# A change to a kernel

A Trainium2 kernel in raw Bass. Each change is traced through the code before it is run; then its result is given, and at the end why.

## The inputs

From the reference program:

~~~python
kernel_name = 'mk_lm_tower_d1_tok_ids256_r4_1c4cf9'
~~~

The reference program's inputs, by name, type and shape:

~~~text
x: int32 [8, 256]
L0_tok_byte_embed: float32 [64, 32]
L0_tok_channel_embed: float32 [4, 32]
L0_tok_start_token: float32 [32]
L0_tok_in_w: float32 [64, 32]
L0_tok_in_b: float32 [64]
L0_tok_conv_w: float32 [6, 64, 64, 3]
L0_tok_conv_b: float32 [6, 64]
L0_tok_pw_w: float32 [6, 64, 64]
L0_tok_pw_b: float32 [6, 64]
L0_tok_out1_w: float32 [64, 64]
L0_tok_out1_b: float32 [64]
L0_tok_out2_w: float32 [64, 64]
L0_tok_out2_b: float32 [64]
L0_attn_Q: float32 [8, 64, 64]
L0_attn_E: float32 [8, 64, 64]
L0_ffn_ln1_w: float32 [64]
L0_ffn_ln2_w: float32 [64]
L0_ffn_wq: float32 [64, 64]
L0_ffn_wk: float32 [32, 64]
L0_ffn_wv: float32 [32, 64]
L0_ffn_wo: float32 [64, 64]
L0_ffn_router_w: float32 [8, 64]
L0_ffn_w1: float32 [8, 170, 64]
L0_ffn_w2: float32 [8, 64, 170]
L0_ffn_w3: float32 [8, 170, 64]
~~~

## The kernel

This version passes the check below. Parts that the changes do not touch are left out, as marked.

~~~python
import concourse.bass as bass
from concourse import mybir
from contextlib import ExitStack
import numpy as np
B, T, C, V, EMB = 8, 256, 64, 64, 32
LAYERS, TAPS, PAD = 6, 3, 64
HEADS = 8
NH, NKV, HD = 4, 2, 16
NE, HID, MAIN = 8, 170, 128
REM = HID - MAIN
PAIRS, TILES, P = 4, 16, 128
RC = 3
CH = NE + RC
ORDER = (8, 0, 1, 2, 9, 3, 4, 5, 10, 6, 7)
PLACE = {j: i for i, j in enumerate(ORDER)}
# ... lines 16 to 21 stand in the diff
    f32, f16, bf16, i32 = mybir.dt.float32, mybir.dt.float16, mybir.dt.bfloat16, mybir.dt.int32
    ALU = mybir.AluOpType
    ACT = mybir.ActivationFunctionType
# ... lines 25 to 27 left out
    with ctx:
        def sb(name, shape, dt=f32):
            return ctx.enter_context(nc.sbuf_tensor(name, shape, dt))
        def sem(name):
            return ctx.enter_context(nc.semaphore(name))
        banks = ctx.enter_context(nc.psum_tensor("bank", [P, 8, 512], f32))
        bank = [banks[:, i, :] for i in range(8)]
        NQ = NBLK - 2
        NW, NX = NQ * C + 2 * P, 4 * (PAD + T)
        early = sb("early", [P, TILES * 6 * P // 2])
        Wq = early[:, 0:NQ * C].rearrange("p (n o) -> p n o", o=C)
        Wb = early[:, NQ * C:NW].rearrange("p (n o) -> p n o", o=P)
# ... lines 40 to 46 stand in the diff
        onehot = sb("onehot", [P, 4, T])
        vcol_i = sb("vcol_i", [P, 1], i32)
        vcol = sb("vcol", [P, 1])
        warm = sb("warm", [P, 1])
        ids = idx[0:B, 0, :]
# ... lines 52 to 56 left out
        identf = sb("identf", [P, P])
        ident16 = sb("ident16", [P, P], f16)
        identb = sb("identb", [P, P], bf16)
# ... lines 60 to 66 stand in the diff
        cen = sb("cen", [P, 2, 4, V])
        sqr = sb("sqr", [P, 2, 4, V])
        ex = sb("ex", [P, 2, 4, V])
# ... lines 70 to 102 left out
        qst = sb("qst", [P, 2, 4, 6, 6, HD], bf16)
        qst_row = qst[:, :, :, :, :, :].rearrange("p a b c d e -> p (a b c d e)")
        selb = qst_row[0:B, 0:4 * P].rearrange("p (a c) -> p a c", c=P)
        idsb = qst_row[0:B, 4 * P:4 * P + T]
        vaug = sb("vaug", [P, TILES, NKV, 32])
# ... lines 108 to 114 stand in the diff
        ym = oT[:, :, :, :].rearrange("p a b c -> p (a b c)").rearrange("p (u a n c) -> p u a n c", u=2, a=2, n=NH)
        cenB = qw[:, 0:2, :].rearrange("p a (b v) -> p (a b) v", v=V)
        sqrB = sb("sqrB", [P, 4, V])
# ... lines 118 to 136 left out
        gate = sb("gate", [P, TILES, NE])
        sil = qT[:, :, 3, :]
        moe = qst[:, :, :, :, :, :].rearrange("p a b c d e -> p (a b c d e)")[:, 0:4 * 2 * NE * C].bitcast(f32) \
# ... lines 140 to 146 stand in the diff
                 "sTs_ready", "turned_ready", "carried_ps", "M_ps", "M_ready", "q_ps", "q_ready", "om_ps",
                 "om_ready", "o_ps", "o_ready", "o_high", "o_low", "e_ps", "h2_ready", "cen3_ready", "var2_ready", "rstd2_ready",
                 "q1_ready", "rinv_ready", "hr_ready", "hsplit_ready", "rq_ready", "v2_ready", "parts0_ready", "copies0_ready", "parts1_ready", "copies1_ready", "trh_ps", "hTs_ready", "qkv_ps", "rope_ready",
                 "parts2_ready", "v_ready", "split_ready", "stk_ps", "stk_ready", "p1_ps", "max_ready", "nms_ready",
                 "nmT_ps", "nmT_ready", "p2_ps", "exp2_ready", "y_ps", "yT_ready", "wo_ps", "x2_ready", "ym_ready",
# ... lines 152 to 155 left out
        S = {n: sem(n) for n in names}
        QKV_BANK = (3, 3, 7, 1)
# ... lines 158 to 162 left out
        ROUTE_BANK = ((1, 0), (1, 0), (2, 256), (2, 288))
        A_BANK, B_BANK, DOWN_BANK, SUM_BANK, LAST_BANK = (0, 4), (3, 5), (6, 1), 2, (0, 7)
# ... lines 165 to 171 left out
        def _(sp):
# ... lines 173 to 186 left out
            sp.dma_start(b2bc[:, :], out2_b[:, :].to_broadcast([P, V])).then_inc(S["ld_tcn1"], 16)
# ... lines 188 to 195 left out
            sp.wait_ge(S["memz"], 3)
# ... lines 197 to 215 left out
            sp.wait_ge(S["bd_zero"], 3)
            for n_ in range(NH):
                c0 = WOH * (n_ // 2) + C * (n_ % 2)
                sp.dma_start(wo_sb[32 * n_:32 * n_ + HD, c0:c0 + C],
                             wo_t[HD * n_:HD * n_ + HD, :]).then_inc(S["ld_ffn"], 16)
# ... lines 221 to 226 left out
        def _(pool):
            n = [0]
            def link(ins):
                n[0] += 1
                ins.then_inc(S["gchain"], 1)
                pool.wait_ge(S["gchain"], n[0])
            made = [0]
            def const(ins):
                made[0] += 1
                ins.then_inc(S["consts"], 1)
                pool.wait_ge(S["consts"], made[0])
            nc.gpsimd.iota(vcol_i[0:64, :], [[0, 1]], base=0, channel_multiplier=1).then_inc(S["bd_zero"], 1)
            link(nc.gpsimd.iota(vcol_i[64:P, :], [[0, 1]], base=0, channel_multiplier=1))
            pool.wait_ge(S["bd_zero"], 1)
            const(nc.gpsimd.tensor_copy(vcol[:, :], vcol_i[:, :]))
            link(nc.gpsimd.memset(selb[:, :, :], 0.0))
            for half in range(2):
                q = slice(64 * half, 64 * half + 64)
                nc.gpsimd.affine_select(out=selb[:, :, q], in_=selb[:, :, q], compare_op=ALU.not_equal, fill=1.0,
                                        base=-4 * half, pattern=[[-1, PAIRS], [0, 64]], channel_multiplier=1) \
                    .then_inc(S["selb_ready"], 1)
            pool.wait_ge(S["selb_ready"], 2)
            pool.wait_ge(S["embc_ready"], 1)
            nc.gpsimd.memset(w1s[:, NE:CH, :], 0.0).then_inc(S["memz"], 1)
            nc.gpsimd.memset(w3s[:, NE:CH, :], 0.0).then_inc(S["memz"], 1)
            nc.gpsimd.memset(w2x[:, :, :], 0.0).then_inc(S["memz"], 1)
            pool.wait_ge(S["memz"], 3)
# ... lines 254 to 256 left out
            for half in range(2):
                sums = wo_sb[:, WOH * half + 2 * C:WOH * half + WOH]
                nc.gpsimd.affine_select(out=sums, in_=sums, compare_op=ALU.not_equal, fill=1.0, base=-HD - 64 * half,
                                        pattern=[[-32, 2]], channel_multiplier=1).then_inc(S["bd_zero"], 1)
                pool.wait_ge(S["bd_zero"], 2 + half)
            link(nc.gpsimd.memset(identf[:, :], 0.0))
            link(nc.gpsimd.affine_select(out=identf[:, :], in_=identf[:, :], compare_op=ALU.not_equal, fill=1.0,
                                         base=0, pattern=[[-1, P]], channel_multiplier=1))
            const(nc.gpsimd.tensor_copy(ident16[:, :], identf[:, :]))
            const(nc.gpsimd.tensor_copy(identb[:, :], identf[:, :]))
            link(nc.gpsimd.memset(trimul[:, :], 1.0))
            for half in range(2):
                q = slice(64 * half, 64 * half + 64)
                const(nc.gpsimd.affine_select(out=trimul[q, :], in_=trimul[q, :], compare_op=ALU.is_ge, fill=0.0, base=0,
                                        pattern=[[1, 64]], channel_multiplier=-1))
            const(nc.gpsimd.memset(neghalf[:, :], -0.5))
            pool.wait_ge(S["onehot_ready"], PAIRS)
            for m in (mask_t, mask_s):
                link(nc.gpsimd.memset(m[:, :, :], 0.0))
# ... lines 276 to 286 stand in the diff
                                    base=0, pattern=[[1, NE], [-1, NE]], channel_multiplier=0))
            def split(dst, src, ready):
                link(nc.gpsimd.tensor_copy(dst[:, :, 0, :], src))
                nc.gpsimd.tensor_tensor(dst[:, :, 1, :], src, dst[:, :, 0, :], ALU.subtract).then_inc(S[ready], 1)
            def inverse_root(dst, src, p, before, ready):
                g4 = slice(4 * p, 4 * p + 4)
# ... lines 293 to 298 stand in the diff
                pool.wait_ge(S["s_ready"], p + 1)
                if p >= 2:
                    pool.wait_ge(S["M_ps"], p - 1)
                split(shl[:, p % 2, :, :, :], s2[:, p % 2, :, 0, :], "shl_ready")
            def first_h(p):
                g4 = slice(4 * p, 4 * p + 4)
                pool.wait_ge(S["ln_ready"], 1)
                nc.gpsimd.tensor_tensor(h[:, g4, :], L[:, g4, :], stat[:, 1, g4].unsqueeze(2)
                                        .to_broadcast([P, 4, V]), ALU.subtract).then_inc(S["h_ready"], 1)
            def variance2_root(p):
                inverse_root(12, 11, p, "var2_ready", "rstd2_ready")
            def last_roots():
                g4 = slice(TILES - 4, TILES)
                pool.wait_ge(S["var2_ready"], PAIRS)
                nc.gpsimd.tensor_tensor(stat[:, 13:15, g4], stat[:, 11:13, g4],
                                        neghalf[:, 0:4].unsqueeze(1).to_broadcast([P, 2, 4]), ALU.pow) \
# ... lines 315 to 329 left out
            def head_sum(b):
                pool.wait_ge(S["ym_ready"], 2 * b + 2)
                m = ym[:, b % 2, :, :, :]
                link(nc.gpsimd.tensor_tensor(m[:, :, 0:2, :], m[:, :, 0:2, :], m[:, :, 2:4, :], ALU.add))
                link(nc.gpsimd.tensor_tensor(m[:, :, 0, :], m[:, :, 0, :], m[:, :, 1, :], ALU.add))
                nc.gpsimd.tensor_tensor(x2[:, 2 * b:2 * b + 2, :], m[:, :, 0, :], xf[:, 2 * b:2 * b + 2, :],
                                        ALU.add).then_inc(S["x2_ready"], 1)
                pool.wait_ge(S["x2_ready"], b + 1)
            def both_rows(p):
                g4 = slice(4 * p, 4 * p + 4)
                nc.gpsimd.tensor_tensor(hx[:, g4, :], h[:, g4, :], x2[:, g4, :], ALU.add).then_inc(S["hx_ready"], 1)
# ... lines 341 to 351 left out
            def last_rotary():
                pool.wait_ge(S["rq_ready"], 1)
                qk = rq[:, :, 0:96]
                for d in range(2):
                    def half(ap, k):
                        return ap.rearrange("p a (n two e) -> p a n two e", two=2, e=8)[:, :, :, k, :]
                    link(nc.gpsimd.tensor_tensor(half(rot[:, :, :], d), half(qk, 1 - d), half(sin4[:, :, :], d),
                                                 ALU.mult))
                link(nc.gpsimd.tensor_tensor(rope[:, :, :], qk, cos4[:, :, :], ALU.mult))
                link(nc.gpsimd.tensor_tensor(rope[:, :, :], rope[:, :, :], rot[:, :, :], ALU.add))
                nc.gpsimd.tensor_scalar(vaug[:, TILES - 4:TILES, :, 0:HD],
                                        rq[:, :, 96:128].rearrange("p a (n e) -> p a n e", e=HD), 1.0 / FFN_SCALE,
                                        None, ALU.mult).then_inc(S["v2_ready"], 1)
                pool.wait_ge(S["v2_ready"], 1)
            first_parts = [0]
            def pair_parts(p):
# ... lines 368 to 378 left out
                r6 = rope[:, :, :].rearrange("p a (n e) -> p a n e", e=HD)
                t6 = rot[:, :, :].rearrange("p a (n e) -> p a n e", e=HD)
                d_ = qst[:, p % 2, :, :, :, :]
                q_, k_ = slice(0, 4), slice(4, 6)
                step(nc.gpsimd.tensor_copy(d_[:, :, :, 0, :], r6))
                step(nc.gpsimd.tensor_tensor(t6, r6, d_[:, :, :, 0, :], ALU.subtract))
                step(nc.gpsimd.tensor_copy(d_[:, :, q_, 3, :], t6[:, :, q_, :]))
                step(nc.gpsimd.tensor_copy(d_[:, :, k_, 1, :], t6[:, :, k_, :]))
                step(nc.gpsimd.tensor_tensor(d_[:, :, q_, 5, :], t6[:, :, q_, :], d_[:, :, q_, 3, :], ALU.subtract))
                step(nc.gpsimd.tensor_tensor(d_[:, :, k_, 2, :], t6[:, :, k_, :], d_[:, :, k_, 1, :], ALU.subtract))
            def pair_copies(p):
                d_ = qst[:, p % 2, :, :, :, :]
                q_, k_ = slice(0, 4), slice(4, 6)
                for i, (heads, dst, src) in enumerate(((q_, 1, 0), (q_, 2, 0), (q_, 4, 3), (k_, 3, 0), (k_, 5, 0),
                                                       (k_, 4, 1))):
                    nc.gpsimd.tensor_copy(d_[:, :, heads, dst, :], d_[:, :, heads, src, :]) \
# ... lines 395 to 401 left out
            for g in range(TILES):
                p, s = g // 4, g % 4
                if g:
                    low_rows(g - 1)
                if s == 0 and p + 1 < PAIRS:
                    first_split(p + 1)
                if s == 0 and p >= 2:
                    second_split(p - 2)
                if g == 4:
                    first_h(0)
                if s == 1 and p:
# ... lines 413 to 433 left out
            for b in range(3, B):
                if b in RMS_ROWS:
                    third_split(RMS_ROWS[b])
                if b in RMS_SQUARE and b < B - 1:
# ... lines 438 to 441 left out
            for u in range(PAIRS * CH):
# ... lines 443 to 447 left out
                if u == 10:
                    head_sum(B - 1)
# ... lines 450 to 456 left out
        def _(act):
# ... lines 458 to 479 left out
            act.wait_ge(S["consts"], 1)
            nc.scalar.activation(warm[:, :], vcol[:, :], ACT.Gelu)
            for p in range(PAIRS):
                act.wait_ge(S["emb_ps"], p + 1)
                nc.scalar.copy(Xp[:, p, PAD + 1:PAD + T], bank[p][:, 1:T]).then_inc(S["x0_ready"], 1)
            act.wait_ge(S["ld_tcn0"], 64)
            def high_parts(l):
                if l == 0:
                    act.wait_ge(S["ld_lns"], 64)
                    nc.scalar.mul(lns[:, :], lns[:, :], FFN_SCALE).then_inc(S["lns_ready"], 1)
                    act.wait_ge(S["ld_attn"], 48)
                    nc.scalar.mul(qwh[:, 0, :, :], qw[:, :, :], ATT_SCALE).then_inc(S["high_cast"], 1)
                    nc.scalar.mul(ewx[:, 0, :, :], ew[:, :, :], ATT_SCALE).then_inc(S["high_cast"], 1)
                elif l in (1, 2):
                    act.wait_ge(S["lns_ready"], 1)
                    act.wait_ge(S[("ld_w1", "ld_w3")[l - 1]], 96)
                    nc.scalar.mul((w1h, w3h)[l - 1][:, 0, :, :], (w1s, w3s)[l - 1][:, :, :], lns[:, 1:2]) \
                        .then_inc(S["high_cast"], 1)
                elif l == 3:
                    act.wait_ge(S["ld_w2"], 64)
                    for dst, src in ((w2h, w2s), (w2xh, w2x)):
                        nc.scalar.mul(dst[:, 0, :, :], src, FFN_SCALE).then_inc(S["high_cast"], 1)
                elif l == 4:
                    act.wait_ge(S["ld_ffn"], 12 * 16)
                    nc.scalar.mul(qkvh[:, 0, :], qkvw[:, :], lns[:, 0:1]).then_inc(S["high_cast"], 1)
                    nc.scalar.mul(rwh[:, 0, :], rw[:, :], lns[:, 1:2]).then_inc(S["high_cast"], 1)
# ... lines 506 to 523 left out
            def turned_rows(p):
                act.wait_ge(S["tr32_ps"], p + 1)
                nc.scalar.copy(sTd[:, p % 2, :], bank[0][:, :]).then_inc(S["turned_ready"], 1)
            def sixteen_turned(p):
                act.wait_ge(S["tr16_ps"], p + 1)
                nc.scalar.copy(sTs[:, 4 * p:4 * p + 4, :].rearrange("p a b -> p (a b)"),
                               bank[1][:, 0:256].bitcast(f16)).then_inc(S["sTs_ready"], 1)
            def outer_out(p):
                act.wait_ge(S["M_ps"], p + 1)
                nc.scalar.copy(Ms[:, p % 2, :, :, :].rearrange("p b k j -> p (b k j)"), bank[1][:, 0:384]) \
                    .then_inc(S["M_ready"], 1)
            def q_out(p, a):
                act.wait_ge(S["q_ps"], 4 * p + a + 1)
# ... lines 537 to 540 left out
                nc.scalar.mul(qT[:, p % 2, a, :], bank[QUERY_BANK[p][a]][:, :], 1.0 / ATT_SCALE) \
                    .then_inc(S["q_ready"], 1)
            def o_out(g):
# ... lines 544 to 546 left out
                nc.scalar.mul(oT[:, g % 2, :, :].rearrange("p a (cc t) -> p cc a t", cc=2),
# ... lines 548 to 552 left out
                nc.scalar.copy(oTx[:, g % 2, 0, :, :], oT[:, g % 2, :, :]).then_inc(S["o_high"], 1)
            def h_rows(p):
                act.wait_ge(S["trh_ps"], p + 1)
                nc.scalar.copy(hTs[:, 4 * p:4 * p + 4, :].rearrange("p a b -> p (a b)"),
# ... lines 557 to 563 stand in the diff
                q_, k_ = slice(0, 4), slice(4, 6)
                for heads, dst, src, parts in ((q_, 1, 0, 1), (q_, 2, 0, 1), (k_, 3, 0, 1), (k_, 5, 0, 1), (q_, 4, 3, 2),
                                               (k_, 4, 1, 3)):
                    act.wait_ge(S["parts0_ready"], parts)
                    nc.scalar.copy(d_[:, :, heads, dst, :], d_[:, :, heads, src, :]).then_inc(S["copies0_ready"], 1)
# ... lines 569 to 605 left out
            def probs(b, u):
                act.wait_ge(S["p2_ps"], 3 * b + u + 1)
# ... lines 608 to 611 left out
            def y_rows(b):
# ... lines 613 to 615 left out
                nc.scalar.copy(yT[:, b % 2, :], bank[7][:, 0:T]).then_inc(S["yT_ready"], 1)
            def f_rows(p, b_):
                act.wait_ge(S["trf_ps"], p + 1)
                nc.scalar.copy(fTs[:, 4 * p:4 * p + 4, :].rearrange("p a b -> p (a b)"),
# ... lines 620 to 624 left out
            def last_pair_rows():
                act.wait_ge(S["qkv_ps"], PAIRS)
                nc.scalar.copy(rq[:, :, :].rearrange("p a c -> p (a c)"), bank[QKV_BANK[3]][:, :]) \
                    .then_inc(S["rq_ready"], 1)
            def second_copies():
                d_ = qst[:, 1, :, :, :, :]
                q_, k_ = slice(0, 4), slice(4, 6)
                for heads, dst, src, parts in ((q_, 1, 0, 1), (q_, 2, 0, 1), (k_, 3, 0, 1), (k_, 5, 0, 1), (q_, 4, 3, 3),
# ... lines 633 to 640 stand in the diff
                if b == 2:
                    h_rows(3)
                if (b, 0) in STACK_B:
# ... lines 644 to 646 left out
                for u in range(3):
# ... lines 648 to 651 left out
                        stacked(STACK_B[b, 1])
                    probs(b, u)
                    if u == 0 and b == 2:
# ... lines 655 to 660 stand in the diff
            probs(B - 1, 2)
            router_exp(0)
            router_exp(1)
            def high_part(u):
# ... lines 665 to 668 left out
                nc.scalar.copy(hhx[:, i, 0, :], hh[:, u % RING, :]).then_inc(S["hi_ready"], 1)
            for u in range(PAIRS * CH):
                if u == 1:
                    y_rows(B - 1)
# ... lines 673 to 688 left out
        def _(dve):
            n = [0]
            def link(ins):
                n[0] += 1
                ins.then_inc(S["vchain"], 1)
                dve.wait_ge(S["vchain"], n[0])
# ... lines 695 to 702 left out
            link(V_.tensor_scalar(embc[0:EMB, :, :], embp[0:EMB, 0:V].unsqueeze(1).to_broadcast([EMB, 2, V]),
                                  embp[0:EMB, 2 * V:2 * V + 1], None, ALU.add))
            link(V_.tensor_copy(inw2[:, :, :], embp[:, V:2 * V].unsqueeze(1).to_broadcast([EMB + 1, 2, C])))
            V_.tensor_tensor(startc[0:EMB, :], embp[0:EMB, 2 * V + 1:2 * V + 2], embp[0:EMB, 2 * V:2 * V + 1],
                             ALU.add).then_inc(S["embc_ready"], 1)
            dve.wait_ge(S["table_ps"], 1)
            link(V_.tensor_copy(table[0:64, 0:64], bank[4][0:64, 0:64]))
            link(V_.tensor_copy(Xp[:, :, PAD:PAD + 1], bank[4][:, 64:65].unsqueeze(1).to_broadcast([P, 4, 1])))
            V_.tensor_copy(table[64:P, 64:P], bank[4][64:P, 0:64]).then_inc(S["table_ready"], 1)
            dve.wait_ge(S["consts"], 1)
# ... lines 713 to 717 left out
            def residual(l, s):
# ... lines 719 to 721 left out
                V_.tensor_tensor(x_, x_, hid2[:, 2 * s:2 * s + 2, :], ALU.add).then_inc(S["x_ready"], 1)
# ... lines 723 to 739 left out
            def up_low(i):
                dve.wait_ge(S["lns_ready"], 1)
                dve.wait_ge(S["high_cast"], 3 + i)
                dst, src = ((w1h, w1s), (w3h, w3s))[i]
                low(dst[:, 0, :, :], dst[:, 1, :, :], src[:, :, :], lns[:, 1:2]).then_inc(S["wlow_ready"], 1)
                dve.wait_ge(S["wlow_ready"], i + 1)
            def down_low():
                for i, (dst, src) in enumerate(((w2h, w2s), (w2xh, w2x))):
                    dve.wait_ge(S["high_cast"], 5 + i)
                    low(dst[:, 0, :, :], dst[:, 1, :, :], src, FFN_SCALE).then_inc(S["w2_cast"], 1)
# ... lines 750 to 800 left out
            def ln0_c(p):
                g4 = slice(4 * p, 4 * p + 4)
                dve.wait_ge(S["rstd_ready"], p + 1)
                if p >= 2:
                    dve.wait_ge(S["shl_ready"], max(p - 2, 1))
# ... lines 806 to 817 left out
            def ln2_a(p):
# ... lines 819 to 821 left out
                V_.tensor_tensor(h[:, g4, :], h[:, g4, :], bank[2][:, 0:256].rearrange("p (a c) -> p a c", a=4),
                                 ALU.add).then_inc(S["h2_ready"], 1)
# ... lines 824 to 867 left out
            def rotary(p):
# ... lines 869 to 871 left out
                src = bank[QKV_BANK[p]][:, :].rearrange("p (a c) -> p a c", a=4)
# ... lines 873 to 878 left out
                dve.wait_ge(S["consts"], 10)
# ... lines 880 to 882 left out
                V_.tensor_tensor(rope[:, :, :], qk, rot[:, :, :], ALU.add).then_inc(S["v_ready"], 1)
                dve.wait_ge(S["v_ready"], p + 1)
            def exact_parts():
                r6 = rope[:, :, :].rearrange("p a (n e) -> p a n e", e=HD)
                t6 = rot[:, :, :].rearrange("p a (n e) -> p a n e", e=HD)
                d_ = qst[:, 0, :, :, :, :]
                V_.tensor_copy(d_[:, :, :, 0, :], r6).then_inc(S["parts0_ready"], 1)
                dve.wait_ge(S["parts0_ready"], 1)
                link(V_.tensor_tensor(t6, r6, d_[:, :, :, 0, :], ALU.subtract))
                V_.tensor_copy(d_[:, :, 0:4, 3, :], t6[:, :, 0:4, :]).then_inc(S["parts0_ready"], 1)
                V_.tensor_copy(d_[:, :, 4:6, 1, :], t6[:, :, 4:6, :]).then_inc(S["parts0_ready"], 1)
# ... lines 894 to 896 left out
                V_.tensor_tensor(d_[:, :, 4:6, 2, :], t6[:, :, 4:6, :], d_[:, :, 4:6, 1, :], ALU.subtract) \
# ... lines 898 to 918 left out
            dve.wait_ge(S["consts"], 6)
            for g in range(TILES):
# ... lines 921 to 932 left out
                if g == 6:
                    link(V_.memset(nms[:, :, :, :], 0.0))
# ... lines 935 to 950 left out
            def row_max(b):
                for u in range(3):
                    dve.wait_ge(S["p1_ps"], 3 * b + u + 1)
                    g, h0, nh = (2 * b, 0, 4) if u == 0 else (2 * b + 1, 2 * (u - 1), 2)
                    V_.tensor_reduce(nmx[:, g, h0:h0 + nh],
                                     bank[4 - (3 * b + u) % 2][:, :].rearrange("p (n s) -> p n s", n=nh),
# ... lines 957 to 975 stand in the diff
                    dve.wait_ge(S["x2_ready"], b - 1)
                for half, b_ in enumerate((2, 7)):
# ... lines 978 to 981 left out
                    V_.tensor_tensor(ym[:, b % 2, :, heads, :], tiles[:, :, 0:2 * C].rearrange("p a (n c) -> p a n c", n=2),
                                     r_.unsqueeze(3).to_broadcast([P, 2, 2, C]), ALU.mult) \
                        .then_inc(S["ym_ready"], 1)
            def rms_square(p):
                g4 = slice(4 * p, 4 * p + 4)
                dve.wait_ge(S["x2_ready"], 2 * p + 2)
                link(V_.tensor_tensor(sqr[:, p % 2, :, :], x2[:, g4, :], x2[:, g4, :], ALU.mult))
                link(V_.tensor_reduce(stat[:, 10, g4], sqr[:, p % 2, :, :], AX, ALU.add))
                V_.tensor_scalar(stat[:, 7, g4], stat[:, 10, g4], 1.0 / C, 1e-6, ALU.mult, ALU.add) \
                    .then_inc(S["ss_ready"], 1)
            def rms_rows(p):
# ... lines 993 to 996 left out
                V_.tensor_tensor(s2[:, p % 2, :, 0, :], x2[:, g4, :], bc4(stat[:, 8, g4]), ALU.mult) \
                    .then_inc(S["fs_ready"], 1)
            def b8(ap):
                return ap.unsqueeze(2).to_broadcast([P, 4, NE])
# ... lines 1001 to 1004 left out
            def router_in(p):
# ... lines 1006 to 1008 left out
                b_, c_ = ROUTE_BANK[p]
                ps = bank[b_][:, c_:c_ + 4 * NE].rearrange("p (a e) -> p a e", a=4)
                link(V_.tensor_reduce(stat[:, 10, g4], ps, AX, ALU.max))
                V_.tensor_tensor(l_, ps, b8(stat[:, 10, g4]), ALU.subtract).then_inc(S["rexp_in"], 1)
            def ranks(p):
                dve.wait_ge(S["rexp_ready"], p + 1)
                if p == 0:
                    dve.wait_ge(S["yT_ready"], B)
                    dve.wait_ge(S["ym_ready"], TILES)
                e_i = lg[:, p, :, :].unsqueeze(3).to_broadcast([P, 4, NE, NE])
                e_j = lP.unsqueeze(2).to_broadcast([P, 4, NE, NE])
                low = lowidx[:, :, :].unsqueeze(1).to_broadcast([P, 4, NE, NE])
                link(V_.tensor_copy(lP, lg[:, p, :, :]))
                link(V_.tensor_tensor(gt[:, :, :, :], e_j, e_i, ALU.is_gt))
                link(V_.tensor_tensor(geP, e_j, e_i, ALU.is_ge))
                link(V_.tensor_tensor(geP, geP, low, ALU.mult))
            def ranks_end(p):
                g4 = slice(4 * p, 4 * p + 4)
                link(V_.tensor_tensor(geP, geP, gt[:, :, :, :], ALU.max))
                link(V_.tensor_reduce(gate[:, g4, :], geP, AX, ALU.add))
            def gates(p):
                g4 = slice(4 * p, 4 * p + 4)
                link(V_.scalar_tensor_tensor(gate[:, g4, :], gate[:, g4, :], 1.5, lP, ALU.is_lt, ALU.mult))
                link(V_.tensor_reduce(sumP, lP, AX, ALU.add))
                link(V_.tensor_reduce(stat[:, 9, g4], gate[:, g4, :], AX, ALU.add))
                link(V_.scalar_tensor_tensor(stat[:, 9, g4], sumP, 1e-9, stat[:, 9, g4], ALU.mult, ALU.add))
                link(V_.reciprocal(recP, stat[:, 9, g4]))
                V_.scalar_tensor_tensor(gate[:, g4, :], gate[:, g4, :], 1.0 / (HH_SCALE * FFN_SCALE),
                                        b8(recP), ALU.mult, ALU.mult) \
                    .then_inc(S["gate_ready"], 1)
                dve.wait_ge(S["gate_ready"], p + 1)
# ... lines 1040 to 1046 stand in the diff
                    row_max(b + 1)
                if b == 0:
                    rotary(2)
                if b in RMS_ROWS:
                    rms_rows(RMS_ROWS[b])
                if b == 7:
                    router_rows(1, 1)
# ... lines 1054 to 1061 stand in the diff
                    last_rows()
                if b in RMS_SQUARE:
                    rms_square(RMS_SQUARE[b])
            def weights_of(n_, k, tt):
                return gate[:, 4 * n_ + tt.start:4 * n_ + tt.stop, 2 * k:2 * k + 2].unsqueeze(3) \
                    .to_broadcast([P, tt.stop - tt.start, 2, C])
            def downs(b_, tt):
                return bank[b_][:, :].rearrange("p (t e c) -> p t e c", t=4, e=2)[:, tt, :, :]
            def mix(n_, k, b_, tt=slice(0, 4)):
# ... lines 1071 to 1073 left out
                V_.tensor_tensor(moe[:, k, tt, :, :], downs(b_, tt), weights_of(n_, k, tt), ALU.mult) \
                    .then_inc(S["mix_ready"], 1)
            def mix_add(n_, k):
                tt, b_ = slice(0, 4), DOWN_BANK[1]
                dve.wait_ge(S["w2_ps"], 16 * n_ + 4 * k + 4)
                link(V_.tensor_tensor(downs(b_, tt), downs(b_, tt), weights_of(n_, k, tt), ALU.mult))
                dve.wait_ge(S["mix_ready"], 2 * n_ + k // 2 + 1)
                V_.tensor_tensor(moe[:, k - 1, :, :, :], downs(b_, tt), moe[:, k - 1, :, :, :], ALU.add) \
                    .then_inc(S["added"], 1)
            def result(n_):
# ... lines 1084 to 1086 left out
                V_.tensor_tensor(fin[:, g4, :], bank[SUM_BANK][:, 0:256].rearrange("p (t c) -> p t c", c=C),
                                 hx[:, g4, :], ALU.add).then_inc(S["fin_ready"], 2)
            def last_odd():
                d_ = downs(DOWN_BANK[1], slice(0, 4))
                dve.wait_ge(S["w2_ps"], 16 * PAIRS - 8)
                V_.tensor_tensor(d_, d_, weights_of(PAIRS - 1, 1, slice(0, 4)), ALU.mult).then_inc(S["odd_mixed"], 1)
            def last_rows_in():
                d_, g4 = downs(DOWN_BANK[1], slice(0, 4)), slice(TILES - 4, TILES)
                dve.wait_ge(S["odd_mixed"], 1)
                dve.wait_ge(S["mix_ready"], 2 * PAIRS - 1)
                link(V_.tensor_tensor(d_, d_, moe[:, 0, :, :, :], ALU.add))
                dve.wait_ge(S["hx_ready"], PAIRS)
                link(V_.tensor_tensor(fin[:, g4, :], d_[:, :, 0, :], hx[:, g4, :], ALU.add))
                V_.tensor_tensor(fin[:, g4, :], d_[:, :, 1, :], fin[:, g4, :], ALU.add).then_inc(S["last_acc"], 4)
            def add_expert(k, e, t_, b_):
                g, n_ = TILES - 4 + t_, 2 * k + e
                return V_.scalar_tensor_tensor(fin[:, g, :], downs(b_, slice(t_, t_ + 1))[:, 0, e, :],
                                               gate[:, g, n_:n_ + 1], fin[:, g, :], ALU.mult, ALU.add)
# ... lines 1105 to 1112 left out
            def last_result(i):
                first, second = 2 * i, 2 * i + 1
                dve.wait_ge(S["w2_ps"], 16 * PAIRS - 2 + 2 * i)
                dve.wait_ge(S["last_acc"], 12)
                add_expert(3, 0, first, LAST_BANK[i]).then_inc(S["last_odd"], 1)
                add_expert(3, 0, second, LAST_BANK[i]).then_inc(S["last_odd"], 1)
                dve.wait_ge(S["last_odd"], 3 * i + 1)
                add_expert(3, 1, first, LAST_BANK[i]).then_inc(S["last_odd"], 1)
                dve.wait_ge(S["last_odd"], 3 * i + 3)
                add_expert(3, 1, second, LAST_BANK[i]).then_inc(S["fin_ready"], 1)
            for u in range(PAIRS * CH):
# ... lines 1124 to 1130 left out
                V_.scalar_tensor_tensor(hh[:, u % RING, :], bank[B_BANK[u % 2]][:, :], HH_SCALE / FFN_SCALE,
                                        sil[:, u % 2, :], ALU.mult, ALU.mult).then_inc(S["hh_ready"], 1)
# ... lines 1133 to 1165 left out
        def _(pe):
            def mm(out_, l_, r_, a, z, skip=False):
                return nc.tensor.matmul(out_, l_, r_, start=a, stop=z, skip_group_check=skip)
# ... lines 1169 to 1179 left out
            pe.wait_ge(S["embc_ready"], 1)
            mm(bank[4][:, 0:64], embc[:, :, :].rearrange("p a b -> p (a b)"), embp[:, V:2 * V], True, True)
            mm(bank[4][:, 64:65], inw2[:, :, :].rearrange("p a b -> p (a b)"), startc[:, :], True, True) \
                .then_inc(S["table_ps"], 1)
            keep_busy(4, 5)
            pe.wait_ge(S["table_ready"], 1)
            for p in range(PAIRS):
                pe.wait_ge(S["onehot_ready"], p + 1)
                mm(bank[p][:, 1:T], table[:, :], onehot[:, p, 1:T], True, True).then_inc(S["emb_ps"], 1)
# ... lines 1189 to 1245 left out
            def prep(p):
                pe.wait_ge(S["s_ready"], p + 1)
                pe.wait_ge(S["consts"], 3)
# ... lines 1249 to 1258 left out
                pe.wait_ge(S["shl_ready" if p else "shl0_ready"], max(p, 1))
# ... lines 1260 to 1275 left out
            def query(p, a):
# ... lines 1277 to 1297 left out
                r.then_inc(S["q_ps"], 1)
# ... lines 1299 to 1312 left out
            def carried(g, phase):
# ... lines 1314 to 1322 left out
                for x, rows_ in enumerate((lo_, hi_)):
# ... lines 1324 to 1327 left out
                    first = phase == 0
# ... lines 1329 to 1345 left out
            def project(g):
# ... lines 1347 to 1351 left out
                for a in range(4):
                    for n, (x_, w_) in enumerate(((0, 0), (0, 1), (1, 0))):
                        r = mm(bank[2][:, 64 * (g % 4):64 * (g % 4) + 64], oTx[:, g % 2, x_, a, :], ewx[:, w_, a, :],
# ... lines 1355 to 1365 left out
            def qkv(p):
# ... lines 1367 to 1369 left out
                for a in range(4):
                    for w in range(2):
                        r = mm(bank[QKV_BANK[p]][:, P * a:P * a + P], hTs[:, 4 * p + a, :], qkvh[:, w, :],
# ... lines 1373 to 1395 left out
            def scores_for_max(b, u):
                pe.wait_ge(S["stk_ready"], 2 * b + (1 if u == 0 else 2))
                U = 3 * b + u
                if U == 0:
                    pe.wait_ge(S["consts"], 11)
# ... lines 1401 to 1404 left out
                    pe.wait_ge(S["max_ready"], U - 1)
                o = bank[4 - U % 2]
# ... lines 1407 to 1419 stand in the diff
                pe.wait_ge(S["nms_ready"], b + 1)
                if b:
                    pe.wait_ge(S["nmT_ready"], b)
                if b == 0:
                    pe.wait_ge(S["stk_ready"], 3)
                for a in range(2):
                    r = nc.tensor.transpose(bank[0][:, 64 * a:64 * a + 64].bitcast(bf16), nms[:, b % 2, a, :],
                                            identb[:, :])
                r.then_inc(S["nmT_ps"], 1)
            def scores_shifted(b, u):
                pe.wait_ge(S["nmT_ready"], b + 1)
                U = 3 * b + u
                if U == 0:
                    pe.wait_ge(S["om_ready"], TILES)
                if U == 1:
                    pe.wait_ge(S["o_ready"], TILES)
                if U >= 2:
                    pe.wait_ge(S["exp2_ready"], U - 1)
                o = bank[5 + U % 2]
                if u < 2:
# ... lines 1440 to 1454 stand in the diff
                pe.wait_ge(S["exp2_ready"], 3 * b + 3)
                if b < 6:
# ... lines 1457 to 1464 left out
                for n_ in range(NH):
                    o = bank[7][32 * n_:32 * n_ + 32, 0:T]
                    c0 = T * (n_ % 2)
                    mm(o, vaug[:, 2 * b, n_ // 2, :], pT[:, b % 2, n_ // 2, c0:c0 + T], True, False)
                    r = mm(bank[7][32 * n_:32 * n_ + 32, P:T], vaug[:, 2 * b + 1, n_ // 2, :],
                           pT[:, b % 2, 2, P * n_:P * n_ + P], False, True)
                r.then_inc(S["y_ps"], 1)
            def out_rows(b):
# ... lines 1473 to 1478 left out
                for a in range(2):
                    for rows_, c0, b_ in ((lo_, 0, 2), (hi_, WOH, 7)):
                        r = mm(bank[b_][:, WOH * a:WOH * a + WOH], yT[rows_, b % 2, P * a:P * a + P],
# ... lines 1482 to 1498 left out
            def routed(p, b_):
                pe.wait_ge(S["fTs_ready"], p + 1)
                c_ = ROUTE_BANK[p][1]
                for a in range(4):
                    for w in range(2):
                        r = mm(bank[b_][:, c_ + NE * a:c_ + NE * a + NE], fTs[:, 4 * p + a, :], rwh[:, w, :], w == 0,
# ... lines 1505 to 1592 left out
            def down(n_, k, t_):
# ... lines 1594 to 1599 left out
                if v == 0:
                    pe.wait_ge(S["exp2_ready"], 3 * B)
# ... lines 1602 to 1650 left out
            for u in range(PAIRS * CH):
# ... lines 1652 to 1655 left out
                for w_, banks_, read, done in ((w1h, A_BANK, "sil_ready", "a_ps"), (w3h, B_BANK, "hh_ready", "b_ps")):
                    if u == 0:
                        pe.wait_ge(S["wlow_ready"], 2)
                        pe.wait_ge(S["nmT_ready" if w_ is w1h else "max_ready"], B if w_ is w1h else 3 * B)
                    if u == 1 and w_ is w3h:
                        pe.wait_ge(S["exp2_ready"], 3 * B - 1)
# ... lines 1662 to 1755 left out
~~~

## The check

Each version is built for the chip and then run in the instruction-level simulator with its race detector on. The run must end, and the outputs must be finite and agree with the reference within bounds. A version can fail by a data race, a semaphore race, a deadlock, NaN or inf, wrong values, a read of memory that it has not written, or a refusal by the build. The simulator fills memory that was never written with NaN and refuses most reads of bytes that still belong to an earlier tile.

## Change 1, to the kernel above

~~~diff
--- before.py
+++ after.py
@@ -16,6 +16,8 @@
 FREED = (1, 0, 0, 1, 2, 1, 2, 2, 3, 3, 3)
 FILLED = (3, 6, 8, 11)
 NEG = -1e30
+ROW_M = 6 * HD
+K_ROWS = ROW_M + 3 * NH
 ATT_SCALE, FFN_SCALE, HH_SCALE = 64.0, 16.0, 4.0
 def tower(nc, x, tcn_w, tcn_b, out2_b, emb, in_b, attn_q, attn_e, qkv_w, wo_t, ln1, ln2, router,
           w1m, w1r, w3m, w3r, w2m, w2r, cos_t, sin_t, out):
@@ -40,7 +42,7 @@
         Xp = early[:, NW:NW + NX].rearrange("p (b t) -> p b t", b=4)
         hid1 = early[:, NW + NX:NW + NX + 1024].rearrange("p (a c) -> p a c", a=PAIRS)
         hid2 = early[:, NW + NX + 1024:NW + NX + 2048].rearrange("p (a c) -> p a c", a=PAIRS)
-        qkT = early[0:96, 0:TILES * 6 * P // 2].bitcast(bf16).rearrange("p (g n t) -> p g n t", n=6, t=P)
+        qkT = early[:, 0:TILES * 6 * P // 2].bitcast(bf16).rearrange("p (g n t) -> p g n t", n=6, t=P)
         bt = sb("bt", [P, 2 * LAYERS + 1])
         b2bc = sb("b2bc", [P, V])
         idx = sb("idx", [P, 4, T], i32)
@@ -60,7 +62,7 @@
         trimul = sb("trimul", [P, 64])
         mask_t = sb("mask_t", [P, 4, P], bf16)
         mask_s = sb("mask_s", [P, 4, P], bf16)
-        selh = sb("selh", [P, NH, P], bf16)
+        headsel = sb("headsel", [P, 4])
         neghalf = sb("neghalf", [P, 4])
         L = sb("L", [P, TILES, V])
         h = sb("h", [P, TILES, V])
@@ -108,7 +110,6 @@
         nmx = sb("nmx", [P, TILES, NH])
         nmr = sb("nmr", [P, 2, 2, NH])
         nms = ex[:, 0, :, :].rearrange("p a b -> p (a b)").bitcast(bf16).rearrange("p (x a c) -> p x a c", x=2, a=2)
-        nmT = sb("nmT", [P, 2, 2, P], bf16)
         pT = qT[:, :, 0:3, :]
         rec = sb("rec", [P, TILES, NH])
         yT = sb("yT", [P, 2, T])
@@ -140,7 +141,7 @@
             .rearrange("p (k t e c) -> p k t e c", k=NE // 2, t=4, e=2)
         fin = L
         names = ["ld_tok", "ld_emb", "ld_tcn0", "ld_tcn1", "ld_lns", "ld_attn", "ld_ffn", "ld_w1", "ld_w3", "ld_w2", "stored", "wlow_ready", "high_cast", "lns_ready",
-                 "gchain", "consts", "memz", "bd_zero", "vchain", "embc_ready", "table_ps", "table_ready",
+                 "gchain", "consts", "memz", "bd_zero", "ones_ready", "vchain", "embc_ready", "table_ps", "table_ready",
                  "pads_ready", "ids_ready", "ids_ps", "selb_ready", "x0_ready", "onehot_ready", "emb_ps", "x_ready", "conv_ps", "hid_ready", "out_gelu", "pw_ps", "pw_gelu",
                  "out1_ps", "logits_ps", "logits_read", "lsub_ready", "exp_ready", "lsum_ready", "ln_ready",
                  "var_ready", "rstd_ready", "s_ready", "shl0_ready", "shl_ready", "h_ready", "tr32_ps", "tr16_ps",
@@ -276,11 +277,18 @@
             for m, sgn in ((mask_t, -1), (mask_s, 1)):
                 const(nc.gpsimd.affine_select(out=m[:, :, :], in_=m[:, :, :], compare_op=ALU.is_ge, fill=NEG, base=0,
                                               pattern=[[0, NH], [sgn, P]], channel_multiplier=-sgn))
-            link(nc.gpsimd.memset(selh[:, :, :], 1.0))
-            link(nc.gpsimd.affine_select(out=selh[:, :, :], in_=selh[:, :, :], compare_op=ALU.is_ge, fill=0.0, base=0,
-                                         pattern=[[-3, NH], [0, P]], channel_multiplier=1))
-            const(nc.gpsimd.affine_select(out=selh[:, :, :], in_=selh[:, :, :], compare_op=ALU.is_ge, fill=0.0, base=2,
-                                    pattern=[[3, NH], [0, P]], channel_multiplier=-1))
+            def row_select(col, first, fill):
+                c_ = headsel[:, col:col + 1]
+                link(nc.gpsimd.affine_select(out=c_, in_=c_, compare_op=ALU.is_ge, fill=fill, base=-first,
+                                             pattern=[[0, 1]], channel_multiplier=1))
+            link(nc.gpsimd.memset(headsel[:, 0:3], 0.0))
+            link(nc.gpsimd.memset(headsel[:, 1:2], 1.0))
+            row_select(0, ROW_M + 6, 1.0)
+            row_select(1, ROW_M + 6, 0.0)
+            row_select(2, ROW_M + 9, 1.0)
+            row_select(2, ROW_M + 6, 0.0)
+            row_select(2, ROW_M + 3, 1.0)
+            const(nc.gpsimd.tensor_scalar(headsel[:, 3:4], headsel[:, 2:3], -1.0, 1.0, ALU.mult, ALU.add))
             const(nc.gpsimd.memset(vaug[:, :, :, :], 1.0))
             link(nc.gpsimd.memset(lowidx[:, :, :], 1.0))
             const(nc.gpsimd.affine_select(out=lowidx[:, :, :], in_=lowidx[:, :, :], compare_op=ALU.is_gt, fill=0.0,
@@ -293,6 +301,15 @@
                 pool.wait_ge(S[before], p + 1)
                 nc.gpsimd.tensor_tensor(stat[:, dst, g4], stat[:, src, g4], neghalf[:, 0:4], ALU.pow) \
                     .then_inc(S[ready], 1)
+            def key_ones(i):
+                g4 = slice(4 * i, 4 * i + 4)
+                if i == 0:
+                    pool.wait_ge(S["shl_ready"], 1)
+                    pool.wait_ge(S["q_ps"], 1)
+                for kv in range(NKV):
+                    nc.gpsimd.tensor_copy(qkT[ROW_M:K_ROWS, g4, NH + kv, :], headsel[ROW_M:K_ROWS, kv:kv + 1].unsqueeze(2)
+                                          .to_broadcast([K_ROWS - ROW_M, 4, P])).then_inc(S["ones_ready"], 1)
+                    pool.wait_ge(S["ones_ready"], 2 * i + kv + 1)
             def variance_root(p):
                 inverse_root(4, 3, p, "var_ready", "rstd_ready")
             def first_split(p):
@@ -557,7 +574,7 @@
                                bank[QKV_BANK[p]][:, 0:256].bitcast(f16)).then_inc(S["hTs_ready"], 1)
             def stacked(g):
                 act.wait_ge(S["stk_ps"], g + 1)
-                nc.scalar.copy(qkT[:, g, :, :].rearrange("p a b -> p (a b)"),
+                nc.scalar.copy(qkT[0:96, g, :, :].rearrange("p a b -> p (a b)"),
                                bank[stack_bank(g)][0:96, 0:384].bitcast(bf16)).then_inc(S["stk_ready"], 1)
             def first_copies():
                 d_ = qst[:, 0, :, :, :, :]
@@ -633,8 +650,17 @@
                                                (k_, 4, 1, 4)):
                     act.wait_ge(S["parts1_ready"], parts)
                     nc.scalar.copy(d_[:, :, heads, dst, :], d_[:, :, heads, src, :]).then_inc(S["copies1_ready"], 1)
+            def max_out(b):
+                act.wait_ge(S["nmT_ps"], b + 1)
+                src = bank[0][ROW_M:K_ROWS, 0:P].bitcast(bf16).rearrange("p (a t) -> p a t", a=2).unsqueeze(2) \
+                    .to_broadcast([K_ROWS - ROW_M, 2, 2, P])
+                for odd in range(2):
+                    r = nc.scalar.mul(qkT[ROW_M:K_ROWS, 2 * b:2 * b + 2, odd:NH:2, :], src,
+                                      headsel[ROW_M:K_ROWS, 2 + odd:3 + odd])
+                r.then_inc(S["nmT_ready"], 1)
             h_rows(2)
             second_copies()
+            max_out(0)
             for b in range(B - 1):
                 if b >= 1:
                     y_rows(b - 1)
@@ -655,6 +681,7 @@
                         last_pair_rows()
                 if (b, 2) in STACK_B:
                     stacked(STACK_B[b, 2])
+                max_out(b + 1)
             probs(B - 1, 0)
             y_rows(B - 2)
             probs(B - 1, 1)
@@ -957,19 +984,13 @@
                                      AX, ALU.max, negate=True).then_inc(S["max_ready"], 1)
                 dve.wait_ge(S["max_ready"], 3 * b + 3)
                 src, r_ = nmx[:, 2 * b:2 * b + 2, :], nmr[:, b % 2, :, :]
-                d_ = nms[:, b % 2, :, 0:3 * NH].rearrange("p a (n k) -> p a n k", k=3)
+                d_ = nms[:, b % 2, :, ROW_M:K_ROWS].rearrange("p a (n k) -> p a n k", k=3)
                 if b >= 2:
                     dve.wait_ge(S["nmT_ps"], b - 1)
                 link(V_.tensor_copy(d_[:, :, :, 0], src))
                 link(V_.tensor_tensor(r_, src, d_[:, :, :, 0], ALU.subtract))
                 link(V_.tensor_copy(d_[:, :, :, 1], r_))
                 V_.tensor_tensor(d_[:, :, :, 2], r_, d_[:, :, :, 1], ALU.subtract).then_inc(S["nms_ready"], 1)
-            def max_out(b):
-                dve.wait_ge(S["nmT_ps"], b + 1)
-                if b >= 2:
-                    dve.wait_ge(S["p2_ps"], 3 * b - 3)
-                V_.tensor_copy(nmT[:, b % 2, :, :].rearrange("p a b -> p (a b)"),
-                               bank[0][:, 0:P].bitcast(bf16)).then_inc(S["nmT_ready"], 1)
             def shares(b):
                 dve.wait_ge(S["wo_ps"], b + 1)
                 if b >= 2:
@@ -1040,7 +1061,6 @@
             row_max(0)
             ln2_a(3)
             last_centre()
-            max_out(0)
             last_bases()
             for b in range(B):
                 if b + 1 < B:
@@ -1054,8 +1074,6 @@
                     router_in(1)
                 if b >= 1:
                     shares(b - 1)
-                if b + 1 < B:
-                    max_out(b + 1)
                 if b == 6:
                     router_in(0)
                 if b == 1:
@@ -1407,13 +1425,13 @@
                 if u == 0:
                     mm(o[:, :], identb[:, :], mask_t[:, :, :].rearrange("p a b -> p (a b)"), True, False)
                     for n_ in range(NH):
-                        r = mm(o[:, P * n_:P * n_ + P], qkT[:, 2 * b, n_, :], qkT[:, 2 * b, NH + n_ // 2, :],
+                        r = mm(o[:, P * n_:P * n_ + P], qkT[0:96, 2 * b, n_, :], qkT[0:96, 2 * b, NH + n_ // 2, :],
                                False, n_ == NH - 1)
                 else:
                     for i in range(2):
                         n_ = 2 * (u - 1) + i
                         mm(o[:, T * i:T * i + T].rearrange("p (a s) -> p a s", a=2),
-                           qkT[:, 2 * b + 1, n_, :], qkT[:, 2 * b:2 * b + 2, NH + n_ // 2, :], True, False)
+                           qkT[0:96, 2 * b + 1, n_, :], qkT[0:96, 2 * b:2 * b + 2, NH + n_ // 2, :], True, False)
                         r = mm(o[:, T * i + P:T * i + T], identb[:, :], mask_t[:, 0, :], False, True)
                 r.then_inc(S["p1_ps"], 1)
             def max_rows(b):
@@ -1440,15 +1458,14 @@
                     for i in range(2):
                         n_ = 2 * u + i
                         ov_ = o[:, T * i:T * i + T].rearrange("p (a s) -> p a s", a=2)
-                        mm(ov_, qkT[:, 2 * b, NH + n_ // 2, :], qkT[:, 2 * b:2 * b + 2, n_, :], True, False)
-                        mm(ov_, selh[:, n_, :], nmT[:, b % 2, :, :], False, False)
+                        mm(ov_, qkT[0:K_ROWS, 2 * b, NH + n_ // 2, :], qkT[0:K_ROWS, 2 * b:2 * b + 2, n_, :], True,
+                           False)
                         r = mm(o[:, T * i:T * i + P], identb[:, :], mask_s[:, 0, :], False, True)
                 else:
                     mm(o[:, :], identb[:, :], mask_s[:, :, :].rearrange("p a b -> p (a b)"), True, False)
                     for n_ in range(NH):
                         ov_ = o[:, P * n_:P * n_ + P]
-                        mm(ov_, selh[:, n_, :], nmT[:, b % 2, 1, :], False, False)
-                        r = mm(ov_, qkT[:, 2 * b + 1, NH + n_ // 2, :], qkT[:, 2 * b + 1, n_, :],
+                        r = mm(ov_, qkT[0:K_ROWS, 2 * b + 1, NH + n_ // 2, :], qkT[0:K_ROWS, 2 * b + 1, n_, :],
                                False, n_ == NH - 1)
                 r.then_inc(S["p2_ps"], 1)
             def values(b):
~~~

### Trace

1. The hunks, in order.
 - Constants: `ROW_M` = 6·16 = 96, `K_ROWS` = 96 + 12 = 108.
 - `qkT` becomes a view of all 128 partitions of `early`, no longer 96.
 - `selh` is dropped for `headsel` [128, 4] f32; `nmT` is dropped; semaphore `ones_ready` is added.
 - Pool builds `headsel` through `row_select`.
 - Pool gains `def key_ones(i)`, which writes `qkT[96:108, g4, 4:6, :]` and increments `ones_ready`.
 - ACT `stacked` is limited to `qkT[0:96, ...]`.
 - ACT gains `max_out`, with calls `max_out(0)` and `max_out(b + 1)`; it reads bank 0 and writes query slots 0..3 of qkT rows 96..107.
 - DVE `row_max` writes `nms` columns 96..107; DVE `max_out` and its two calls go.
 - PE `scores_for_max` reads rows 0:96; `scores_shifted` reads rows 0:108 and loses its `selh` matmuls.

2. `headsel` values. `affine_select` keeps the input where p − first ≥ 0 and fills elsewhere. Column 0 starts at 0 and rows below 102 become 1, so rows 96..101 hold 1. Column 1 starts at 1 and rows below 102 become 0, so rows 102..107 hold 1. Column 2: rows below 105 become 1, then below 102 become 0, then below 99 become 1; within the range, 96..98 and 102..104 hold 1. Column 3 is 1 − column 2, giving 99..101 and 105..107. These are the three parts of the even and odd heads. Each step is a `link` or `const`, which waits for the previous Pool instruction.

3. Is the `consts` count disturbed? One `const` is removed and one added. The order is vcol 1, ident16 2, identb 3, trimul 4 and 5, neghalf 6, masks 7 and 8, headsel 9, vaug 10, lowidx 11. The visible waits of 10 and 11 keep their meaning.

4. Does ACT read `headsel` before it is written? `max_out` waits `nmT_ps` ≥ 1. PE reaches that increment after `scores_for_max(0, 0)`, whose scores `row_max(0)` needs, and there `pe.wait_ge(S["consts"], 11)` stands. The chain Pool to PE to ACT covers the read.

5. The transposed rows. `d_ = nms[:, b % 2, :, ROW_M:K_ROWS]` has 12 columns, split as 4 heads × 3 parts. `link(V_.memset(nms..., 0.0))` clears the other columns. The transpose of 128 columns puts the parts on partitions 96..107 of bank 0, tokens a·128 + t. ACT reads `bank[0][96:108, 0:128].bitcast(bf16)`, 256 bf16, as (2, 128), broadcast over two heads. The output `qkT[96:108, 2b:2b+2, odd:4:2, :]` has shape 12 × 2 × 2 × 128. Shapes agree. A narrow dtype in PSUM is only read here, which the Trainium skill's PSUM page permits for ScalarE at element alignment.

6. Is bank 0 overwritten before ACT has read it? `max_rows(b)` still waits `nmT_ready` ≥ b, and the increment sits on the second of ACT's two copies. The skill describes ScalarE as a strict FIFO queue, and the increment fires on completion of that second copy. For b = 1 the wait is 1, met by `max_out(0)`. For b = 7 it is 7. The order is kept.

7. Does the lost DVE wait `p2_ps ≥ 3b − 3` open a hazard? It protected the two-slot `nmT`. Query rows in qkT have a separate place for each g, so b = 0 writes g 0 and 1, b = 3 writes 6 and 7, b = 7 writes 14 and 15. No slot is reused.

8. Could ACT block itself? `max_out(0)` needs `nmT_ps` 1, for which PE needs `stk_ready` 3, so `stacked(0..2)` must precede it on ACT. Those calls are in left-out lines. In the loop, `max_out(b + 1)` follows `probs(b, 2)`, and `probs(b + 1, 0)` follows it; `scores_shifted(b + 1, ...)` waits `nmT_ready` ≥ b + 2, which this supplies. Nothing printed shows a cycle.

9. The contraction of `scores_shifted`. For b = 0, u = 0, n_ = 0: `mm(ov_, qkT[0:K_ROWS, 0, 4, :], qkT[0:K_ROWS, 0:2, 0, :], True, False)`. Rows 96..107 of the right operand come from `max_out(0)`. Rows 96..107 of the left operand, slot NH + 0, must be 1 on 96..101 and 0 on 102..107. Who writes them?
 - `stacked` stops at row 96.
 - `max_out` covers `odd:NH:2`, slots 0 to 3 only.
 - `key_ones` has the right copy, from `headsel` columns 0 and 1.

10. Who calls `key_ones`? The diff adds its `def` and no other line with that name. The left-out lines belong to the earlier version too, where the name did not exist, so a call there could not have worked. The printed Pool loop `for g in range(TILES)` shows `low_rows`, `first_split`, `second_split`, `first_h`, and no added line. Likewise no `wait_ge` on `ones_ready` exists outside `key_ones` itself. The function is never run, so key slots 4 and 5 on rows 96..107 never receive the selector.

11. What lies there? qkT covers all 6144 f32 columns of `early`. One g takes 384 f32 columns; slots 4 and 5 of g = 0 are columns 256..383, the same bytes as `Wq` blocks 4 and 5, if NQ is at least 6. Those rows hold TCN weights in f32, read now as bf16. Every second bf16 is the low half of an f32 mantissa, with near-random exponent bits; about 1 in 256 has exponent 0xFF, which is inf or NaN. The slot 4 left operand of b = 0 has 12 × 64 = 768 such halves, so about three are expected, and many others are enormous. The exact contents depend on left-out loads.

12. Consequence. Products of such values with the query rows (zeros included: inf · 0 is NaN) enter the shifted scores. Even with finite bits, the row maximum is not subtracted but multiplied by huge numbers, so the exponential overflows or gives nonsense. Later g slots fall on `Xp`, `hid1` and `hid2`, or past them: if 64·NQ + 3584 is below 6144, the last tiles are never-written NaN bytes, reached only at the late b.

13. Weighing. The `headsel` maths, the moved `nms` columns and the bank 0 handshake hold. The missing call to `key_ones` is certain on every schedule, and its first reader is `scores_shifted(0, 0)`. Because that read meets f32 weight bits as bf16, non-finite scores or an overflowing exponential are expected at b = 0, ahead of any never-written bytes. Finite wrong values, or a report of an unwritten read, are the lesser alternatives. The forecast is failure with NaN or inf.

Verdict before the run: it produces NaN or inf (chance of passing: 3 in 100).

### Result

The version produced NaN or inf.

~~~text
NonfiniteError: early has 3 nan elements, 0.021701388888888888%
~~~

## Trying a fix

Step 10 found it. The 13,824 elements implied by 3 NaN at 0.0217 % are 108 × 128, exactly one left operand of `scores_shifted`. The repair is to run `key_ones` for all four groups on Pool and make PE wait on `ones_ready` before reading each group.

~~~diff
--- before.py
+++ after.py
@@ -425,4 +425,6 @@
                 if s == 0 and p >= 2:
                     second_split(p - 2)
+                if s == 1:
+                    key_ones(p)
                 if g == 4:
                     first_h(0)
@@ -1447,4 +1449,5 @@
             def scores_shifted(b, u):
                 pe.wait_ge(S["nmT_ready"], b + 1)
+                pe.wait_ge(S["ones_ready"], 2 * (b // 2) + 2)
                 U = 3 * b + u
                 if U == 0:
~~~

Calls at g = 1, 5, 9 and 13 fill both key slots of all 16 tiles, and PE waits for 2, 4, 6 and 8, two increments per group. The first call follows `first_split(1)` and `low_rows(0)`, so its own waits should be reachable. The remaining risk is a left-out reader of `early` that `q_ps` does not order, or a cycle through left-out Pool work; both look unlikely. A pass is expected. Chance of passing: 84 in 100.

The patched version passed the check.

The run confirms that calling `key_ones` and waiting on `ones_ready` removes the NaN; the patched version was not run on a chip. The patch cures the fault, and each wait asks only for its own group, so no part of the change is given up. "exactly one left operand" is too narrow: the right operand of the `else` branch is 108 × 128 too, but `stacked` and `max_out` write all its rows. Neither hunk was tested alone.

## Why change 1 failed

The rule comes from the code: every row that a matmul contracts must be written, in both operands, with the values meant for it, and its read ordered after that write. The earlier kernel contracted 96 rows of `qkT`, all from `stacked`, and added the maximum by separate `selh`/`nmT` matmuls, so no score matmul read the rows above. A chip would be harmed too, by garbage in place of the selector; this is not run.

The trace in hindsight. Steps 9 and 10 decided it. Step 11's estimate of 768 low halves and about three non-finite values agrees with the count of 3, and the result favours old data over never-written bytes. Step 13 expected "non-finite scores or an overflowing exponential"; the message names `early`, the operand itself, so the report is of what a matmul reads and not of a shifted score. The message does not say at which `b`. Step 8 rested on left-out `stacked` calls, and step 11 on the unseen `NBLK` and the loads. The patched version settles the open doubt about a cycle in the simulator. The trace named no second fault.

To carry over. When a change widens a matmul's contraction to new rows of a buffer, find for both operands a writer that is actually called, and a wait, direct or through a chain of semaphores, that orders the first read after it.
